# A change to a kernel

A Trainium2 kernel in raw Bass. Each change is traced through the code before it is run; then its result is given, and at the end why.

## The inputs

From the reference program:

~~~python
kernel_name = 'mk_adaln_d2_jaxref_r4_5ddfe7'
~~~

The reference program's inputs, by name, type and shape:

~~~text
L0_attn_x: float32 [16, 512, 256]
L0_attn_Wk: float32 [256, 256]
L0_attn_Wq: float32 [256, 256]
L0_attn_Wv: float32 [256, 256]
L0_attn_Wu: float32 [256, 256]
L0_attn_kln_w: float32 [16]
L0_attn_kln_b: float32 [16]
L0_attn_qln_w: float32 [16]
L0_attn_qln_b: float32 [16]
L0_ffn_w1_w: float32 [1024, 256]
L0_ffn_w1_s: float32 [1024]
L0_ffn_w2_w: float32 [1024, 256]
L0_ffn_w2_s: float32 [1024]
L0_ffn_h1_w: float32 [1024, 1024]
L0_ffn_h1_s: float32 [1024]
L0_ffn_h2_w: float32 [1024, 1024]
L0_ffn_h2_s: float32 [1024]
L0_ffn_w3_w: float32 [256, 1024]
L0_ffn_w3_s: float32 [256]
L0_c: float32 [16, 256]
L0_wmod: float32 [256, 1536]
L1_attn_W_in: float32 [256, 1024]
L1_attn_W_xproj: float32 [512, 96]
L1_attn_W_dt: float32 [64, 512]
L1_attn_b_dt: float32 [512]
L1_attn_A_log: float32 [512, 16]
L1_attn_D: float32 [512]
L1_attn_W_out: float32 [512, 256]
L1_ffn_weight: float32 [256, 256]
L1_ffn_bias: float32 [256]
L1_c: float32 [16, 256]
L1_wmod: float32 [256, 1536]
~~~

## The kernel

This version passes the check below. Parts that the changes do not touch are left out, as marked.

~~~python
from collections import namedtuple
from contextlib import ExitStack
import numpy as np
import concourse.bass as bass
from concourse import mybir
F32 = mybir.dt.float32
F32R = mybir.dt.float32r
I32 = mybir.dt.int32
ALU = mybir.AluOpType
ACT = mybir.ActivationFunctionType
AX = mybir.AxisListType
P = 128
D = 256
DC = D // P
T = 512
TT = T // P
HEADS = 16
HS = D // HEADS
HC = P // HS
HID = 1024
HM = HID // P
# ... lines 22 to 28 left out
QB = 32
BIG = 1.0e30
LN_EPS = 1e-5
# ... lines 32 to 37 stand in the diff
Norm = namedtuple("Norm", "number outs")
Pass = namedtuple("Pass", "b att fin pre ffn nxt first before")
def build(nc, a, y_fm, x2_store=None):
    B = a["x_fm"].shape[0] - 1
    ctx = ExitStack()
    with ctx:
        def sb(name, shape, dt=F32):
            return ctx.enter_context(nc.sbuf_tensor(name, shape, dt))
        def sem(name):
            s = ctx.enter_context(nc.semaphore(name))
            sems.append(s)
            return s
# ... lines 50 to 54 left out
        ident_r = sb("ident_r", [P, P], mybir.dt.bfloat16)
        causal_r = sb("causal_r", [P, P], mybir.dt.bfloat16)
# ... lines 57 to 102 left out
        apart = sb("apart", [P, 3072])
# ... lines 104 to 113 left out
        REST = 7168
# ... lines 115 to 118 left out
        k_ver = part(REST, 2, DC, T)
        q_ver = part(REST + 2048, 2, DC, T)
        probs = [part(REST + 4096 + G_AT[i], 4, G_WIDTH[i]) for i in range(3)]
        v_pad = part(REST + 9216, TT, HEADS, 32)
        row_max = part(REST + 11264, 2, TT, P)
# ... lines 124 to 140 left out
        ps = ctx.enter_context(nc.psum_tensor("ps", [P, 8, 512], F32))
        def bank(i):
            return ps[:, i, :]
        loaded, c_loaded, mod_loaded = sem("loaded"), sem("c_loaded"), sem("mod_loaded")
# ... lines 145 to 150 stand in the diff
        f_mean, f_cent, f_sq, f_var, f_log, f_rstd, f_norm = (
            sem(n) for n in ("f_mean", "f_cent", "f_sq", "f_var", "f_log", "f_rstd", "f_norm"))
        next_mod, next_mean_done, next_cent, next_sq, next_var_done, next_ln, next_rstd_ready, next_norm = (
            sem(n) for n in ("next_mod", "next_mean_done", "next_cent", "next_sq", "next_var_done", "next_ln", "next_rstd_ready", "next_norm"))
        qk_done, v_done, qk_squared, qk_summed, qk_logged, qk_rstd_ready, v_copied, qk_normed = (
            sem(n) for n in ("qk_done", "v_done", "qk_squared", "qk_summed", "qk_logged", "qk_rstd_ready", "v_copied", "qk_normed"))
        pads_clear, ones_set, ver_even, ver_odd = (sem(n) for n in ("pads_clear", "ones_set", "ver_even", "ver_odd"))
        s_done, max_ready, max_turned, q_shifted, st_done, exp_done, p_masked, pv_done = (
            sem(n) for n in ("s_done", "max_ready", "max_turned", "q_shifted", "st_done", "exp_done", "p_masked", "pv_done"))
        o_copied, o_summed, o_logged, o_inverted, o_normed, att_out, att_added = (
# ... lines 161 to 274 left out
        LATER_LOADS = [(wm[1], "wmod1"), (a_rows(), "a_log"), (ffw.rearrange("p a b -> p (a b)"), "ffw")] + [(whole(t), name) for t, name in LATER]
# ... lines 276 to 280 left out
        def copy_modulation(act, i, bk):
            act.activation(mod[i][:, :, 0:B], bank(bk)[:, 0:6 * DC * B].rearrange("p (a b) -> p a b", b=B), ACT.Copy).then_inc(set_act, 1)
# ... lines 283 to 299 left out
        def opening():
            n_opening = 11
            with nc.Block() as block:
# ... lines 303 to 366 left out
                def _(dve):
# ... lines 368 to 377 left out
                    G = DC * 2 * D // HS
                    dve.tensor_reduce(grp, w_h, AX.X, ALU.add).then_inc(set_dve, 1)
                    dve.wait_ge(set_dve, n + 1)
                    dve.tensor_scalar(grp, grp, 1.0 / HS, None, ALU.mult).then_inc(set_dve, 1)
                    dve.wait_ge(set_dve, n + 2)
                    dve.tensor_tensor(w_h, w_h, grp[:, :, None].to_broadcast([P, G, HS]), ALU.subtract).then_inc(set_dve, 1)
                    for p in range(2):
                        dve.tensor_scalar(qkw[:, 4 * p:4 * p + 2], qk_in[:, 0:2], pair_cols[:, p:p + 1], 1.0 / float(np.sqrt(HS)),
                                          ALU.mult, ALU.mult).then_inc(set_dve, 1)
                        dve.tensor_scalar(qkw[:, 4 * p + 2:4 * p + 4], qk_in[:, 2:4], pair_cols[:, p:p + 1], None, ALU.mult).then_inc(set_dve, 1)
                    dve.wait_ge(set_dve, n + 7)
# ... lines 389 to 394 stand in the diff
            pe.wait_ge(mod_loaded, 16)
            for m in ms:
                mm = modulation(pe, 1, m, 6)
            if m == 6 * DC - 1:
                mm.then_inc(set_pe, 1)
        def check_pe(pe, *tiles):
            for t in tiles:
                pe.wait_ge(w_split, t + 1)
                for half in range(2):
                    mm = pe.matmul(bank(5)[0:1, :], ones_col[:, :], unequal[:, t % SLOTS, half * T:(half + 1) * T],
# ... lines 405 to 414 stand in the diff
            gates_of(dve, 1, 2)
            dve.tensor_scalar(a_neg[:, :, :], a_neg[:, :, :], -1.0, None, ALU.mult).then_inc(set_dve, 1)
            dve.tensor_scalar(bdt_neg[:, :], bdt_neg[:, :], -1.0, None, ALU.mult).then_inc(set_dve, 1)
        def feed_dve(dve):
            for i in range(QN):
                quant(dve, ffw, DC * D // QB, set_dve, 12, i)
# ... lines 421 to 427 left out
        def feed_act(act):
            act.wait_ge(set_pe, 2)
            act.activation(wdq[:, :, :], bank(2).rearrange("p (c n) -> p c n", c=DC), ACT.Copy).then_inc(set_act, 1)
# ... lines 431 to 550 left out
        def heads_of(quad):
            return [quad // 2 * HC + 2 * g + quad % 2 for g in range(4)]
# ... lines 553 to 591 left out
        def gpsimd_pass(pool, p):
            b, att, fin, pre, ffn, nxt, first = p.b, p.att, p.fin, p.pre, p.ffn, p.nxt, p.first
            since, k_pre, k_fin, k_ffn = counting(p)
            def clear():
# ... lines 596 to 598 left out
                if att:
                    pool.wait_ge(mid_done, since(mid_done, 0))
                    pool.memset(v_pad.rearrange("p a b c -> p (a b c)"), 0.0).then_inc(pads_clear, 1)
                    pool.memset(row_max.rearrange("p a b c -> p (a b c)"), 0.0).then_inc(pads_clear, 1)
                    pool.wait_ge(pads_clear, since(pads_clear, 1))
                    pool.memset(v_pad[:, :, :, HS:HS + 1], 1.0).then_inc(ones_set, 1)
            def causal_probs(quad, u):
                if att:
                    for j, at in T_GROUPS[u]:
# ... lines 608 to 613 stand in the diff
                    if j >= 1:
                        pool.wait_ge(tail_acc, since(tail_acc, IM * (j - 1) + 2 * h + 2))
                    pool.tensor_tensor(pair_of(acc, h), pair_of(acc, h), pair_of(hb, h), ALU.add).then_inc(tail_acc, 2)
            def head_add(j, h):
# ... lines 618 to 691 left out
            def quant_at(pair, i):
                if fin:
                    quant(pool, xd_rows[:, pair, :, :], PAIR, quantised, since(quantised, QN * pair), i)
            if not first:
# ... lines 696 to 788 left out
                add(11, 0)
# ... lines 790 to 889 stand in the diff
            def pre_mean():
                if pre:
                    pe.wait_ge(rotated, since(rotated, 0))
                    pe.wait_ge(f_cent, since(f_cent, 0))
                    if att:
                        pe.wait_ge(qk_normed, since(qk_normed, 3))
                    pe_mean(pe, xb, k_pre, FB)
            def pre_var():
# ... lines 898 to 902 left out
            def tail_spread(which, j):
# ... lines 904 to 1107 left out
            def fin_mean():
                if fin:
                    pe.wait_ge(out_added, since(out_added, DC))
                    pe_mean(pe, xc, k_fin, FA)
            def fin_var():
                if fin:
                    pe_var(pe, k_fin, FB)
# ... lines 1115 to 1137 left out
            def scores(quad, u):
# ... lines 1139 to 1151 left out
                elif u == 0:
                    pe.wait_ge(q_shifted, since(q_shifted, quad))
                else:
                    pe.wait_ge(exp_done, since(exp_done, 3 * (quad - 1) + u))
                for i, at in S_GROUPS[u]:
                    w = (i + 1) * P
                    for g in range(4):
                        r = slice(32 * g, 32 * g + 32)
                        pe.matmul(bank(g)[:, at:at + w], q_ver[r, p, c, i * P:(i + 1) * P], k_ver[r, p, c, 0:w], start=True, stop=False)
# ... lines 1161 to 1166 stand in the diff
                    if quad >= 1:
                        pe.wait_ge(exp_done, since(exp_done, 3 * quad))
                    for i in range(TT):
                        mm = pe.transpose(bank(0)[:, i * P:(i + 1) * P], row_max[:, quad % 2, i, :], ident[:, :])
                    mm.then_inc(max_turned, 1)
            def scores_turned(quad, u):
# ... lines 1173 to 1187 left out
            def values(quad, u):
# ... lines 1189 to 1203 left out
            def row_sums(quad):
                if att:
                    pe.wait_ge(o_copied, since(o_copied, quad + 1))
                    pe.matmul(bank(4), sum_sel[:, :], o_sb[:, quad, :], start=True, stop=True).then_inc(o_summed, 1)
# ... lines 1208 to 1370 left out
            else:
# ... lines 1372 to 1517 stand in the diff
                    up_low(0, exact)
# ... lines 1519 to 1572 left out
        def scalar_pass(act, p):
            b, att, fin, pre, ffn, nxt, first = p.b, p.att, p.fin, p.pre, p.ffn, p.nxt, p.first
            since, k_pre, k_fin, k_ffn = counting(p)
            def split(*tiles):
                if first:
                    for t in tiles:
                        split_act(act, t)
# ... lines 1580 to 1638 left out
            def ffn_square(c):
                if ffn:
                    act.wait_ge(f_cent, since(f_cent, c + 1))
                    act.activation(ln_s[:, c, :], ln_x[:, c, :], ACT.Square).then_inc(f_sq, 1)
# ... lines 1643 to 1656 left out
            def ffn_round(c):
                ffn_affine(c, h_parts[0], h_rounded)
            def ffn_full(c):
                ffn_affine(c, h_ln, ln_out)
# ... lines 1661 to 1666 left out
            def round_up(n):
                if ffn:
                    act.wait_ge(gated_up, since(gated_up, n + 1))
                    act.activation(hid_a[0][:, n, :], full[n % 4], ACT.Copy).then_inc(up_rounded, 1)
# ... lines 1671 to 1705 left out
            def pre_square():
                if pre:
                    act.wait_ge(hid_split, since(hid_split, 0))
                    act_square(act, k_pre)
            def pre_rstd():
                if pre:
                    act_rstd(act, k_pre, FA)
# ... lines 1713 to 1783 left out
            def copy_bc():
# ... lines 1785 to 1789 left out
            def dt_bias(m):
# ... lines 1791 to 1795 left out
            def softplus():
                if pre:
                    act.wait_ge(dt_min, since(dt_min, IM))
                    act.activation(dt, dt, ACT.Exp, scale=-1.0).then_inc(dt_exp, 1)
                    act.wait_ge(dt_exp, since(dt_exp, 1))
                    act.activation(dt, dt, ACT.Ln, bias=1.0).then_inc(dt_log, 1)
            def exp_probs(quad, u):
                if att:
                    if quad == 0:
                        act.wait_ge(mid_done, since(mid_done, 0))
# ... lines 1806 to 1811 stand in the diff
                    act.wait_ge(pv_done, since(pv_done, 3 * (quad + 1)))
                    act.activation(o_sb[:, quad, :], bank(4), ACT.Copy).then_inc(o_copied, 1)
            def invert_sums(quad):
                if att:
# ... lines 1816 to 1818 left out
                    act.activation(bank(4), o_log, ACT.Exp, scale=-1.0).then_inc(o_inverted, 1)
            def skip(m):
# ... lines 1821 to 1825 left out
            def fin_square():
                if fin:
                    act.wait_ge(hid_split, since(hid_split, 0))
                    act_square(act, k_fin)
            def fin_rstd():
                if fin:
                    act_rstd(act, k_fin, FB)
            def fin_affine():
                if fin:
                    act.wait_ge(mod_ready, since(mod_ready, 2 * att + pre + 2 * fin))
                    act_affine(act, h_ln, k_fin, m2, CB, SB)
            def fin_rows(pair):
# ... lines 1838 to 1854 left out
            def store_y():
                if fin:
                    act.wait_ge(out_ready, since(out_ready, DC))
                    act.dma_start(y_fm[b - 2], xc[:, :, :]).then_inc(stored, 16)
            if not first:
# ... lines 1860 to 2013 left out
                next_square()
                next_rstd()
                next_affine()
                decay(11, 1)
                rotate_b()
                if ffn and not att:
                    feed_act(act)
            else:
                split(0, 1)
# ... lines 2023 to 2199 stand in the diff
            def split(*tiles):
                if first:
                    for t in tiles:
                        split_dve(dve, t)
            def pick_mod():
                dve.wait_ge(ln_out, DC * sum(q.pre + q.fin + q.ffn for q in p.before))
# ... lines 2206 to 2210 left out
                for on, dst, layer, at in picks:
                    if on:
                        src = mod[layer][:, :, at:at + 1] if isinstance(at, int) else mod[layer][:, :, bass.ds(at, 1)]
# ... lines 2214 to 2223 left out
            def pick_next():
# ... lines 2225 to 2229 left out
            def spread():
                return bank(SPREAD)[:, None, :].to_broadcast([P, 2, T])
# ... lines 2232 to 2317 left out
            def ffn_scale(c):
                if ffn:
                    dve.wait_ge(f_rstd, since(f_rstd, 1))
                    dve.tensor_tensor(ln_x[:, c, :], ln_x[:, c, :], bank(4), ALU.mult).then_inc(f_norm, 1)
# ... lines 2322 to 2339 left out
            def next_scale():
                if nxt:
                    dve.wait_ge(next_rstd_ready, since(next_rstd_ready, 1))
                    dve.tensor_tensor(ln_x[:, :, :], ln_x[:, :, :], bcast_c(bank(7)), ALU.mult).then_inc(next_norm, 1)
            def pre_centre():
# ... lines 2345 to 2351 left out
            def pre_scale():
                if pre:
                    dve_scale(dve, k_pre, FA)
            def normalise(i):
                if att:
                    rs = qk_rs[i]
                    dve.wait_ge(qk_rstd_ready, since(qk_rstd_ready, i + 1))
                    dve.tensor_tensor(rs, bank(QK_BANK[i]), rs, ALU.mult).then_inc(qk_normed, 1)
            def find_max(quad, u):
                if att:
                    p = quad % 2
                    dve.wait_ge(s_done, since(s_done, 3 * quad + u + 1))
                    if quad == 0 and u == 0:
                        dve.wait_ge(pads_clear, since(pads_clear, 2))
                    for i, at in S_GROUPS[u]:
# ... lines 2367 to 2372 stand in the diff
                    dve.wait_ge(max_turned, since(max_turned, quad + 1))
                    dve.tensor_tensor(q_ver[:, p, c, :], q_ver[:, p, c, :], bank(0), ALU.add).then_inc(q_shifted, 1)
            def weigh(quad):
                if att:
                    dve.wait_ge(o_inverted, since(o_inverted, quad + 1))
                    dve.tensor_tensor(o_sb[:, quad, :], o_sb[:, quad, :], bank(4), ALU.mult).then_inc(o_normed, 1)
# ... lines 2379 to 2384 left out
            def split_bc():
# ... lines 2386 to 2388 left out
            def clip_dt():
# ... lines 2390 to 2392 left out
            def out_add(m):
# ... lines 2394 to 2398 left out
            def fin_centre():
                if fin:
                    dve_centre(dve, xc, k_fin, FA)
            def fin_scale():
                if fin:
                    dve_scale(dve, k_fin, FB)
# ... lines 2405 to 2415 left out
            if not first:
# ... lines 2417 to 2559 left out
                next_scale()
                times_b(11, 1)
                times_c(11, 0)
                ffn_add(0)
                ffn_add(1)
                scan(11, 1)
                times_c(11, 1)
            else:
# ... lines 2568 to 2737 stand in the diff
                def _(sp):
# ... lines 2739 to 3057 left out
                    def skip(m):
                        act.activation(skips[m], bank(m % 2), ACT.Identity, scale=d_skip[:, m:m + 1]).then_inc(skip_ready, 1)
# ... lines 3060 to 3062 left out
                    def copy_bc():
                        act.wait_ge(tail_c, TAIL)
                        act.activation(rows_bc, bank(4), ACT.Copy).then_inc(xd_copied, 1)
                    def dt_bias(m):
                        act.wait_ge(dt_done, m + 1)
                        act.activation(step[:, m, :], bank(m % 2), ACT.Relu, bias=bdt_neg[:, m:m + 1], scale=-1.0).then_inc(dt_min, 1)
# ... lines 3069 to 3073 left out
                    def gate_silu(m):
                        act.wait_ge(z_done, m + 1)
                        act.activation(z_last[:, m, :], bank(m), ACT.Silu).then_inc(z_ready, 1)
# ... lines 3077 to 3210 left out
                    def split_bc():
                        dve.wait_ge(xd_copied, 2)
                        dve.tensor_tensor(rows_bc[BC2:P, :], bank(4)[BC2:P, :], rows_bc[BC2:P, :].bitcast(F32), ALU.subtract).then_inc(xd_split, 1)
                    def clip_dt(h):
                        dve.wait_ge(dt_log, h + 1)
                        dve.tensor_scalar(pair_of(step, h), pair_of(step, h), 0.001, 0.1, ALU.max, ALU.min).then_inc(dt_ready, 1)
# ... lines 3217 to 3403 left out
~~~

## The check

Each version is built for the chip and then run in the instruction-level simulator with its race detector on. The run must end, and the outputs must be finite and agree with the reference within bounds. A version can fail by a data race, a semaphore race, a deadlock, NaN or inf, wrong values, a read of memory that it has not written, or a refusal by the build. The simulator fills memory that was never written with NaN and refuses most reads of bytes that still belong to an earlier tile. The race detector takes semaphore waits and drains, with what follows from them, as order. Queue order serves between TensorE's matmuls and transposes, except in the row-tile case below; on another engine it does not order a compute instruction's write after an earlier compute instruction's read, whatever the distance. It also counts as data races, when nothing orders them, two engines on one PSUM bank and 32-partition quadrant, reads included; two matmuls from different row tiles of one tiling mode into one bank and quadrant; and two Pool instructions in which different Q7 cores both read or both write the same 16 partitions, the cores being counted from each operand's start partition. A wait on an engine's compute instruction covers its earlier compute instructions. Most reads of SBUF or PSUM bytes last written under another tensor's name are refused, padding included.

## Change 1, to the kernel above

~~~diff
--- before.py
+++ after.py
@@ -32,6 +32,9 @@
 QUADS = 4
 S_GROUPS = [[(3, 0)], [(2, 0), (0, 384)], [(1, 0)]]
 T_GROUPS = [[(0, 0)], [(1, 0), (3, 384)], [(2, 0)]]
+S_ALONE = [(0, 1, 2), (0, 1, 2), (0, 2, 1), (0, 2, 1)]
+T_ALONE = [(0, 1, 2), (2, 0, 1), (2, 0, 1), (2, 0, 1)]
+V_ALONE = [(0, 1, 2), (0, 2, 1), (0, 2, 1), (0, 2, 1)]
 G_WIDTH = [512, 512, 256]
 G_AT = [0, 2048, 4096]
 SA, CA, GA, SB, CB, GB = (DC * i for i in range(6))
@@ -145,6 +148,7 @@
         set_pe, set_act, set_dve, set_pool = (sem(f"set_{e}") for e in ("pe", "act", "dve", "pool"))
         x_loaded = sem("x_loaded")
         stored = sem("stored")
+        two_done = sem("two_done")
         mod_ready = sem("mod_ready")
         ln_mean, ln_cent, ln_sq, ln_var, ln_log, ln_rstd, ln_norm, ln_out = (
             sem(n) for n in ("ln_mean", "ln_cent", "ln_sq", "ln_var", "ln_log", "ln_rstd", "ln_norm", "ln_out"))
@@ -389,6 +393,16 @@
                     for p in range(2):
                         dve.tensor_tensor(qkw[:, 4 * p + 3:4 * p + 4], qkw[:, 4 * p + 3:4 * p + 4], pair_cols[:, 2 + p:3 + p], ALU.add).then_inc(set_dve, 1)
                     dve.wait_ge(set_dve, n + 9)
+        def scored(quad, u):
+            return 3 * quad + S_ALONE[quad].index(u) + 1
+        def expd(quad, u):
+            return 3 * quad + T_ALONE[quad].index(u) + 1
+        def valued(quad, u):
+            return 3 * quad + V_ALONE[quad].index(u) + 1
+        def masked(quad, u):
+            order = T_ALONE[quad]
+            return 4 * quad + sum(len(T_GROUPS[v]) for v in order[:order.index(u) + 1])
+        pair_banks = ps[:, 6:8, :].rearrange("p a (b w) -> p b a w", b=2)
         unequal = hb.rearrange("p a t -> p (a t)").bitcast(mybir.dt.bfloat16).rearrange("p (n c) -> p n c", c=HM * P)
         SLOTS = 8
         def later_pe(pe, *ms):
@@ -405,10 +419,11 @@
                                    start=(t == 0 and half == 0), stop=(t == FT - 1 and half == 1))
                 mm.then_inc(w_measured, 1)
         def later_act(act):
+            act.wait_ge(set_pe, 1)
+            copy_modulation(act, 1, 6)
+        def later_exp(act):
             act.wait_ge(loaded, 16 * (N_LATER - 1))
             act.activation(a_rows(), a_rows(), ACT.Exp).then_inc(set_act, 1)
-            act.wait_ge(set_pe, 1)
-            copy_modulation(act, 1, 6)
         def later_dve(dve):
             dve.wait_ge(set_act, 2)
             scales_of(dve, 1)
@@ -608,6 +623,11 @@
                         pool.wait_ge(exp_done, since(exp_done, 3 * quad + u + 1))
                         blk = probs[u][:, :, at:at + P]
                         pool.affine_select(blk, blk, [[0, 4], [1, P]], ALU.is_ge, 0.0, base=0, channel_multiplier=-1).then_inc(p_masked, 1)
+            def mask_alone(quad, u):
+                for j, at in T_GROUPS[u]:
+                    pool.wait_ge(exp_done, expd(quad, u))
+                    blk = probs[u][:, :, at:at + P]
+                    pool.affine_select(blk, blk, [[0, 4], [1, P]], ALU.is_ge, 0.0, base=0, channel_multiplier=-1).then_inc(p_masked, 1)
             def tail_add(j, h):
                 if fin:
                     pool.wait_ge(tail_y, since(tail_y, IM * j + 2 * h + 2))
@@ -790,100 +810,18 @@
                 add(11, 1)
             else:
                 clear()
-                tail_times(0)
-                tail_add(0, 0)
-                tail_add(0, 1)
-                tail_times(1)
-                tail_add(1, 0)
-                tail_add(1, 1)
-                causal_probs(0, 0)
-                tail_times(2)
-                causal_probs(0, 1)
-                causal_probs(0, 2)
-                tail_add(2, 0)
-                tail_add(2, 1)
-                tail_times(3)
-                causal_probs(1, 0)
-                tail_add(3, 0)
-                gate_out(0)
-                tail_add(3, 1)
-                gate_out(1)
-                causal_probs(1, 1)
-                make_u(0)
-                make_u(1)
-                head_times(0)
-                causal_probs(1, 2)
-                causal_probs(2, 0)
-                head_add(0, 0)
-                causal_probs(2, 1)
-                head_add(0, 1)
-                quant_at(0, 3)
-                causal_probs(2, 2)
-                causal_probs(3, 0)
-                quant_at(0, 12)
-                causal_probs(3, 1)
-                quant_at(1, 3)
-                causal_probs(3, 2)
-                quant_at(1, 12)
-                head_add(1, 0)
-                head_times(1)
-                head_add(1, 1)
-                times_b(2, 3)
-                split_h(0)
-                split_h(1)
-                add(2, 0)
-                split_hid(0)
-                times_b(3, 3)
-                add(2, 1)
-                split_hid(1)
-                split_hid(2)
-                split_hid(3)
-                split_hid(4)
-                split_hid(5)
-                split_hid(6)
-                split_hid(7)
-                times_b(4, 3)
-                add(3, 0)
-                split_hid(8)
-                add(3, 1)
-                split_hid(9)
-                times_b(5, 3)
-                add(4, 0)
-                add(4, 1)
-                split_hid(10)
-                times_b(6, 3)
-                split_hid(11)
-                add(5, 0)
-                split_hid(12)
-                add(5, 1)
-                split_hid(13)
-                split_hid(14)
-                times_b(7, 3)
-                split_hid(15)
-                add(6, 0)
-                add(6, 1)
-                split_hid(16)
-                add(7, 0)
-                times_b(8, 3)
-                add(7, 1)
-                split_hid(17)
-                add(8, 0)
-                add(8, 1)
-                times_b(9, 3)
-                times_b(10, 3)
-                split_hid(18)
-                split_hid(19)
-                split_hid(20)
-                add(9, 0)
-                split_hid(21)
-                split_hid(22)
-                split_hid(23)
-                add(9, 1)
-                add(10, 0)
-                add(10, 1)
-                times_b(11, 3)
-                add(11, 0)
-                add(11, 1)
+                mask_alone(0, 0)
+                mask_alone(0, 1)
+                mask_alone(0, 2)
+                mask_alone(1, 2)
+                mask_alone(1, 0)
+                mask_alone(1, 1)
+                mask_alone(2, 2)
+                mask_alone(2, 0)
+                mask_alone(2, 1)
+                mask_alone(3, 2)
+                mask_alone(3, 0)
+                mask_alone(3, 1)
         def tensor_pass(pe, p):
             b, att, fin, pre, ffn, nxt, first = p.b, p.att, p.fin, p.pre, p.ffn, p.nxt, p.first
             since, k_pre, k_fin, k_ffn = counting(p)
@@ -1161,6 +1099,73 @@
                     for g in range(4):
                         mm = pe.matmul(bank(g)[:, at + i * P:at + w], ident_r[:, :], causal_r[:, :], start=False, stop=True)
                 mm.then_inc(s_done, 1)
+            def scores_alone(quad, u):
+                c, p = quad // 2, quad % 2
+                apart = u == 2 and quad >= 1
+                if u == 0:
+                    pe.wait_ge((ver_even, ver_odd)[p], 2 * c + 2)
+                if quad == 0:
+                    if u:
+                        pe.wait_ge(max_ready, u)
+                elif u == 0:
+                    pe.wait_ge(q_shifted, quad)
+                elif u == 1:
+                    pe.wait_ge(exp_done, expd(quad - 1, 0))
+                elif quad == 1:
+                    pe.wait_ge(qk_normed, 4)
+                    pe.wait_ge(set_act, 1)
+                else:
+                    pe.wait_ge(exp_done, expd(quad - 1, 2))
+                for i, at in S_GROUPS[u]:
+                    w = (i + 1) * P
+                    to = [pair_banks[:, g // 2, g % 2, 0:w] if apart else bank(g)[:, at:at + w] for g in range(4)]
+                    for gs in ((0, 1), (2, 3)) if apart else ((0, 1, 2, 3),):
+                        if apart and gs[0]:
+                            pe.wait_ge(two_done, 2 * quad - 1)
+                        for g in gs:
+                            r = slice(32 * g, 32 * g + 32)
+                            pe.matmul(to[g], q_ver[r, p, c, i * P:(i + 1) * P], k_ver[r, p, c, 0:w], start=True, stop=False)
+                        for g in gs:
+                            mm = pe.matmul(to[g][:, i * P:w], ident_r[:, :], causal_r[:, :], start=False, stop=True)
+                        if apart and gs[0] == 0:
+                            mm.then_inc(two_done, 1)
+                mm.then_inc(s_done, 1)
+            def turned_alone(quad, u):
+                c, p = quad // 2, quad % 2
+                apart = u == 2 and quad >= 1
+                if u == T_ALONE[quad][0]:
+                    pe.wait_ge(q_shifted, quad + 1)
+                if not apart:
+                    if u < 2 and quad + 1 < QUADS:
+                        pe.wait_ge(max_ready, scored(quad + 1, u))
+                    elif u == 1:
+                        pe.wait_ge(exp_done, expd(quad, 0))
+                    elif u == 2:
+                        pe.wait_ge(exp_done, expd(quad, 1))
+                for j, at in T_GROUPS[u]:
+                    w = T - j * P
+                    for g in range(4):
+                        r = slice(32 * g, 32 * g + 32)
+                        to = pair_banks[:, g // 2, g % 2, 0:w] if apart else bank(g)[:, at:at + w]
+                        if apart and g == 2:
+                            mm.then_inc(two_done, 1)
+                            pe.wait_ge(two_done, 2 * quad)
+                        mm = pe.matmul(to, k_ver[r, p, c, j * P:(j + 1) * P], q_ver[r, p, c, j * P:T], start=True, stop=True)
+                mm.then_inc(st_done, 1)
+            def values_alone(quad, u):
+                pe.wait_ge(p_masked, masked(quad, u))
+                if u == 0:
+                    if quad >= 1:
+                        pe.wait_ge(o_normed, quad)
+                    else:
+                        pe.wait_ge(v_copied, 2)
+                        pe.wait_ge(ones_set, 1)
+                for j, at in T_GROUPS[u]:
+                    w = T - j * P
+                    for g, h in enumerate(heads_of(quad)):
+                        mm = pe.matmul(bank(4)[32 * g:32 * g + 32, j * P:T], v_pad[:, j, h, :], probs[u][:, g, at:at + w],
+                                       start=(j == 0), stop=(j == (2 if quad == 0 else 3)))
+                mm.then_inc(pv_done, 1)
             def turn_max(quad):
                 if att:
                     pe.wait_ge(max_ready, since(max_ready, 3 * (quad + 1)))
@@ -1372,146 +1377,88 @@
                 project(0)
                 project(1)
                 head_var(0)
-                tail_spread(0, 0)
                 head_var(1)
                 project(2)
-                scores(0, 0)
+                scores_alone(0, 0)
                 head_var(2)
                 project(3)
-                if first:
-                    check_pe(pe, 0, 1)
-                scores(0, 1)
+                check_pe(pe, 0)
+                scores_alone(0, 1)
                 head_var(3)
-                pre_mean()
                 project_v(0)
-                tail_spread(1, 0)
-                if first:
-                    check_pe(pe, 2)
-                scores(0, 2)
+                check_pe(pe, 1)
+                scores_alone(0, 2)
                 project_v(1)
-                if first:
-                    check_pe(pe, 3)
+                check_pe(pe, 2)
                 turn_max(0)
-                tail_spread(0, 1)
-                if first:
-                    check_pe(pe, 4)
-                scores(1, 0)
-                if first:
-                    later_pe(pe, 0, 1, 2)
-                pre_var()
-                if first:
-                    check_pe(pe, 5)
-                scores_turned(0, 0)
-                tail_spread(1, 1)
-                scores(1, 1)
-                if first:
-                    later_pe(pe, 3, 4, 5)
-                tail_spread(0, 2)
-                if first:
-                    check_pe(pe, 6, 7, 8)
-                scores_turned(0, 1)
-                tail_spread(1, 2)
-                in_proj(0)
-                in_proj(1)
-                scores(1, 2)
-                if first:
-                    later_pe(pe, 6, 7, 8)
-                in_proj(2)
-                if first:
-                    check_pe(pe, 9, 10)
-                scores_turned(0, 2)
-                values(0, 0)
-                values(0, 1)
+                check_pe(pe, 3)
+                scores_alone(1, 0)
+                check_pe(pe, 4, 5)
+                turned_alone(0, 0)
+                later_pe(pe, 0, 1, 2)
+                scores_alone(1, 1)
+                later_pe(pe, 3, 4, 5)
+                turned_alone(0, 1)
+                later_pe(pe, 6, 7, 8)
+                turned_alone(0, 2)
+                later_pe(pe, 9, 10, 11)
+                scores_alone(1, 2)
+                values_alone(0, 0)
+                check_pe(pe, 6)
                 turn_max(1)
-                tail_spread(0, 3)
-                values(0, 2)
-                if first:
-                    check_pe(pe, 11, 12)
-                scores(2, 0)
-                if first:
-                    later_pe(pe, 9, 10, 11)
+                values_alone(0, 1)
+                scores_alone(2, 0)
+                turned_alone(1, 2)
+                values_alone(0, 2)
+                check_pe(pe, 7, 8)
+                turned_alone(1, 0)
                 row_sums(0)
-                in_proj(3)
-                if first:
-                    check_pe(pe, 13)
-                scores_turned(1, 0)
-                x_proj()
-                tail_spread(1, 3)
-                scores(2, 1)
-                dt_proj(0)
-                dt_proj(1)
-                dt_proj(2)
-                if first:
-                    check_pe(pe, 14, 15)
-                scores_turned(1, 1)
-                dt_proj(3)
-                scores(2, 2)
-                if first:
-                    check_pe(pe, 16)
-                values(1, 0)
-                head_spread(0, 0)
-                if first:
-                    check_pe(pe, 17)
-                scores_turned(1, 2)
-                out_proj(0)
+                scores_alone(2, 2)
+                check_pe(pe, 9)
+                scores_alone(2, 1)
+                turned_alone(1, 1)
+                check_pe(pe, 10)
+                values_alone(1, 0)
+                values_alone(1, 2)
+                check_pe(pe, 11)
                 turn_max(2)
-                values(1, 1)
-                if first:
-                    check_pe(pe, 18)
-                scores(3, 0)
-                out_proj(1)
-                if first:
-                    check_pe(pe, 19)
-                scores_turned(2, 0)
-                fin_mean()
-                head_spread(1, 0)
-                scores(3, 1)
-                values(1, 2)
-                fin_var()
-                if first:
-                    check_pe(pe, 20, 21)
-                scores_turned(2, 1)
+                scores_alone(3, 0)
+                check_pe(pe, 12)
+                turned_alone(2, 2)
+                values_alone(1, 1)
+                turned_alone(2, 0)
+                check_pe(pe, 13)
                 row_sums(1)
-                scores(3, 2)
-                fin_turn(0)
-                head_spread(0, 1)
-                scores_turned(2, 2)
+                scores_alone(3, 2)
+                scores_alone(3, 1)
+                check_pe(pe, 14)
+                turned_alone(2, 1)
+                check_pe(pe, 15)
+                values_alone(2, 0)
+                values_alone(2, 2)
+                check_pe(pe, 16)
                 turn_max(3)
-                values(2, 0)
-                scores_turned(3, 0)
-                values(2, 1)
-                values(2, 2)
-                scores_turned(3, 1)
+                turned_alone(3, 2)
+                turned_alone(3, 0)
+                values_alone(2, 1)
+                check_pe(pe, 17, 18)
+                turned_alone(3, 1)
                 row_sums(2)
-                fin_turn(1)
-                scores_turned(3, 2)
-                head_spread(1, 1)
+                check_pe(pe, 19)
+                values_alone(3, 0)
+                values_alone(3, 2)
+                check_pe(pe, 20)
                 att_proj(0, 0)
                 att_proj(0, 1)
-                values(3, 0)
-                values(3, 1)
-                values(3, 2)
-                row_sums(3)
                 att_proj(1, 0)
                 att_proj(1, 1)
-                gate_in(0)
+                values_alone(3, 1)
+                check_pe(pe, 21)
                 att_proj(2, 0)
                 att_proj(2, 1)
+                row_sums(3)
                 att_proj(3, 0)
                 att_proj(3, 1)
-                fin_back(0)
-                fin_back(1)
-                ffn_mean(0)
-                ffn_mean(1)
-                gate_in(1)
-                ffn_var(0)
-                ffn_var(1)
-                spread(0, 2)
-                fin_ff(0)
-                gate_in(2)
-                spread(1, 2)
-                fin_ff(1)
-                gate_in(3)
                 def feed_forward(exact):
                     up_high(0, exact)
                     up_high(1, exact)
@@ -1806,6 +1753,14 @@
                     act.wait_ge(st_done, since(st_done, 3 * quad + u + 1))
                     if quad >= 1:
                         act.wait_ge(pv_done, since(pv_done, 3 * (quad - 1) + u + 1))
+                    act.activation(probs[u], ps[:, 0:4, 0:G_WIDTH[u]], ACT.Exp).then_inc(exp_done, 1)
+            def exp_alone(quad, u):
+                act.wait_ge(st_done, expd(quad, u))
+                if quad >= 1:
+                    act.wait_ge(pv_done, valued(quad - 1, u))
+                if u == 2 and quad >= 1:
+                    act.activation(probs[u].rearrange("p (b a) w -> p b a w", b=2), pair_banks, ACT.Exp).then_inc(exp_done, 1)
+                else:
                     act.activation(probs[u], ps[:, 0:4, 0:G_WIDTH[u]], ACT.Exp).then_inc(exp_done, 1)
             def copy_out(quad):
                 if att:
@@ -2023,177 +1978,58 @@
                 square(0)
                 square(1)
                 head_rstd(0)
-                copy_tail(0)
                 head_rstd(1)
                 even_version(0)
                 even_version(1)
                 square(2)
                 odd_version(0)
                 split(2)
-                tail_decay(0, 0, 1, 2, 3)
                 head_rstd(2)
                 odd_version(1)
                 square(3)
-                odd_version(2)
                 split(3)
                 head_rstd(3)
+                copy_v(0)
                 even_version(2)
-                copy_v(0)
-                split(4, 5)
-                tail_decay(1, 0, 1, 2, 3)
-                copy_tail(1)
-                pre_square()
+                split(4)
                 copy_v(1)
-                split(6, 7, 8)
-                pre_rstd()
-                exp_probs(0, 0)
-                split(9, 10, 11)
-                tail_decay(2, 0, 1, 2, 3)
-                copy_tail(2)
-                pre_affine()
-                exp_probs(0, 1)
-                split(12)
-                copy_xp(0)
-                exp_probs(0, 2)
+                split(5)
+                odd_version(2)
+                exp_alone(0, 0)
+                split(6, 7)
+                exp_alone(0, 1)
+                later_act(act)
+                exp_alone(0, 2)
+                even_version(3)
+                split(8, 9)
                 odd_version(3)
-                even_version(3)
-                split(13)
-                copy_tail(3)
-                copy_xp(1)
+                exp_alone(1, 2)
                 copy_out(0)
-                split(14, 15, 16)
-                copy_xp(2)
-                tail_decay(3, 0, 1)
-                copy_xp(3)
-                tail_decay(3, 2, 3)
-                exp_probs(1, 0)
+                split(10)
+                exp_alone(1, 0)
                 invert_sums(0)
-                split(17, 18)
-                copy_xd()
-                copy_bc()
-                dt_bias(0)
-                dt_bias(1)
-                dt_bias(2)
-                exp_probs(1, 1)
+                split(11, 12)
+                exp_alone(1, 1)
+                split(13, 14)
+                exp_alone(2, 2)
+                copy_out(1)
+                split(15)
+                exp_alone(2, 0)
+                invert_sums(1)
+                split(16, 17)
+                exp_alone(2, 1)
+                split(18)
+                exp_alone(3, 2)
+                exp_alone(3, 0)
+                copy_out(2)
                 split(19)
-                dt_bias(3)
-                softplus()
-                copy_head(0)
-                exp_probs(1, 2)
-                split(20, 21)
-                head_decay(0, 0, 1)
-                skip(0)
-                exp_probs(2, 0)
-                skip(1)
-                skip(2)
-                skip(3)
-                fin_square()
-                head_decay(0, 2, 3)
-                copy_out(1)
-                fin_rstd()
-                exp_probs(2, 1)
-                invert_sums(1)
-                fin_affine()
-                head_decay(1, 0, 1)
-                fin_rows(0)
-                exp_probs(2, 2)
-                head_decay(1, 2, 3)
-                copy_head(1)
-                exp_probs(3, 0)
-                copy_out(2)
-                if first:
-                    later_act(act)
-                exp_probs(3, 1)
+                exp_alone(3, 1)
                 invert_sums(2)
-                fin_rows(1)
-                exp_probs(3, 2)
+                split(20)
+                split(21)
                 copy_out(3)
-                copy_z(0)
                 invert_sums(3)
-                ffn_square(0)
-                ffn_square(1)
-                fin_cols()
-                copy_z(1)
-                copy_b(2)
-                ffn_rstd()
-                ffn_round(0)
-                ffn_round(1)
-                ffn_full(0)
-                ffn_full(1)
-                gate_silu(2)
-                gate_silu(3)
-                decay(2, 0)
-                gate_silu_copied()
-                up_gate(0)
-                decay(2, 1)
-                fin_bias(0)
-                up_gate(1)
-                round_up(0)
-                up_gate(2)
-                copy_b(3)
-                fin_bias(1)
-                decay(3, 0)
-                up_gate(3)
-                round_up(1)
-                round_up(2)
-                up_gate(4)
-                round_up(3)
-                round_up(4)
-                up_gate(5)
-                copy_b(4)
-                up_gate(6)
-                decay(3, 1)
-                round_up(5)
-                up_gate(7)
-                round_up(6)
-                round_up(7)
-                decay(4, 0)
-                gelu(0)
-                store_y()
-                decay(4, 1)
-                gelu(1)
-                copy_b(5)
-                decay(5, 0)
-                gelu(2)
-                copy_b(6)
-                gelu(3)
-                decay(5, 1)
-                decay(6, 0)
-                gelu(4)
-                gelu(5)
-                decay(6, 1)
-                copy_b(7)
-                gelu(6)
-                decay(7, 0)
-                gelu(7)
-                decay(7, 1)
-                copy_b(8)
-                decay(8, 0)
-                gelu(8)
-                gelu(9)
-                decay(8, 1)
-                gelu(10)
-                copy_b(9)
-                decay(9, 0)
-                gelu(11)
-                decay(9, 1)
-                copy_b(10)
-                gelu(12)
-                gelu(13)
-                decay(10, 0)
-                gelu(14)
-                decay(10, 1)
-                gelu(15)
-                copy_b(11)
-                rotate_c()
-                next_square()
-                decay(11, 0)
-                next_rstd()
-                decay(11, 1)
-                next_affine()
-                rotate_b()
-                if ffn and not att:
-                    feed_act(act)
+                later_exp(act)
         def vector_pass(dve, p):
             b, att, fin, pre, ffn, nxt, first = p.b, p.att, p.fin, p.pre, p.ffn, p.nxt, p.first
             since, k_pre, k_fin, k_ffn = counting(p)
@@ -2367,6 +2203,19 @@
                         cols = row_max[:, p, i, :].rearrange("p (g r) -> p g r", r=32)[:, :, HS * (1 - p)]
                         ins = dve.tensor_reduce(cols, ps[:, 0:4, at:at + (i + 1) * P], AX.X, ALU.max, negate=True)
                     ins.then_inc(max_ready, 1)
+            def max_alone(quad, u):
+                p = quad % 2
+                dve.wait_ge(s_done, scored(quad, u))
+                if quad == 0 and u == 0:
+                    dve.wait_ge(pads_clear, 2)
+                for i, at in S_GROUPS[u]:
+                    cols = row_max[:, p, i, :].rearrange("p (g r) -> p g r", r=32)[:, :, HS * (1 - p)]
+                    if u == 2 and quad >= 1:
+                        cols = cols.rearrange("p (b a) -> p b a", b=2)
+                        ins = dve.tensor_reduce(cols, pair_banks, AX.X, ALU.max, negate=True)
+                    else:
+                        ins = dve.tensor_reduce(cols, ps[:, 0:4, at:at + (i + 1) * P], AX.X, ALU.max, negate=True)
+                ins.then_inc(max_ready, 1)
             def shift_q(quad):
                 if att:
                     c, p = quad // 2, quad % 2
@@ -2568,170 +2417,50 @@
                 split(0, 1)
                 normalise(0)
                 normalise(1)
-                tail_in(0, 0)
                 pick_mod()
-                find_max(0, 0)
-                tail_scan(0, 0)
+                max_alone(0, 0)
                 normalise(2)
                 split(2)
-                find_max(0, 1)
+                max_alone(0, 1)
+                normalise(3)
                 split(3)
-                tail_scan(0, 1)
-                tail_out(0, 0)
-                find_max(0, 2)
+                max_alone(0, 2)
                 split(4)
-                tail_out(0, 1)
                 shift_q(0)
-                pre_centre()
-                normalise(3)
                 split(5)
-                find_max(1, 0)
-                split(6, 7, 8)
-                tail_in(1, 0)
-                tail_scan(1, 0)
-                pre_scale()
-                tail_scan(1, 1)
-                tail_out(1, 0)
-                tail_out(1, 1)
-                find_max(1, 1)
-                split(9, 10)
-                tail_in(2, 0)
-                tail_scan(2, 0)
-                tail_out(2, 0)
-                find_max(1, 2)
-                split(11, 12)
-                tail_scan(2, 1)
-                tail_out(2, 1)
+                max_alone(1, 0)
+                split(6)
+                max_alone(1, 1)
+                split(7)
+                max_alone(1, 2)
                 shift_q(1)
+                split(8)
+                max_alone(2, 0)
+                split(9)
+                max_alone(2, 2)
+                weigh(0)
+                max_alone(2, 1)
+                split(10, 11)
+                shift_q(2)
+                split(12)
+                max_alone(3, 0)
                 split(13)
-                tail_in(3, 0)
-                find_max(2, 0)
-                split(14, 15)
-                tail_scan(3, 0)
-                tail_scan(3, 1)
-                tail_out(3, 0)
-                split_bc()
-                find_max(2, 1)
-                split(16)
-                tail_out(3, 1)
-                weigh(0)
+                max_alone(3, 2)
+                split(14)
+                weigh(1)
+                max_alone(3, 1)
+                split(15, 16)
+                shift_q(3)
                 split(17)
-                find_max(2, 2)
                 split(18)
-                clip_dt()
-                shift_q(2)
+                weigh(2)
                 split(19)
-                out_add(0)
-                find_max(3, 0)
-                split(20, 21)
-                head_in(0, 0)
-                out_add(1)
-                head_scan(0, 0)
-                fin_centre()
-                head_out(0, 0)
-                find_max(3, 1)
-                head_scan(0, 1)
-                fin_scale()
-                head_out(0, 1)
-                find_max(3, 2)
-                quant_at(0, 0, 1, 2)
-                weigh(1)
-                shift_q(3)
-                quant_at(0, 4, 5, 6, 7, 8, 9, 10, 11)
-                head_in(1, 0)
-                quant_at(1, 0, 1, 2)
-                weigh(2)
-                if first:
-                    later_dve(dve)
-                quant_at(1, 4, 5, 6, 7, 8, 9, 10, 11)
-                pick_next()
-                head_scan(1, 0)
+                split(20)
+                split(21)
                 weigh(3)
-                head_out(1, 0)
+                later_dve(dve)
                 att_add(0)
                 att_add(1)
-                ffn_centre(0)
-                ffn_centre(1)
-                head_scan(1, 1)
-                head_out(1, 1)
-                ffn_scale(0)
-                ffn_scale(1)
-                times_b(2, 0)
-                ff_add(0)
-                times_b(2, 1)
-                ff_add(1)
-                scan(2, 0)
-                times_c(2, 0)
-                gate_up(0)
-                scan(2, 1)
-                gate_up(1)
-                times_c(2, 1)
-                gate_up(2)
-                times_b(3, 0)
-                gate_up(3)
-                times_b(3, 1)
-                gate_up(4)
-                scan(3, 0)
-                gate_up(5)
-                times_c(3, 0)
-                gate_up(6)
-                times_b(4, 0)
-                gate_up(7)
-                if ffn and not att:
-                    feed_dve(dve)
-                times_b(4, 1)
-                scan(3, 1)
-                scan(4, 0)
-                times_c(3, 1)
-                scan(4, 1)
-                times_c(4, 0)
-                times_b(5, 0)
-                times_b(5, 1)
-                times_c(4, 1)
-                scan(5, 0)
-                times_b(6, 0)
-                times_b(6, 1)
-                times_c(5, 0)
-                scan(5, 1)
-                times_c(5, 1)
-                scan(6, 0)
-                scan(6, 1)
-                times_b(7, 0)
-                times_c(6, 0)
-                scan(7, 0)
-                times_b(7, 1)
-                times_c(6, 1)
-                scan(7, 1)
-                times_c(7, 0)
-                times_b(8, 0)
-                times_b(8, 1)
-                times_c(7, 1)
-                scan(8, 0)
-                scan(8, 1)
-                times_c(8, 0)
-                times_b(9, 0)
-                times_c(8, 1)
-                times_b(9, 1)
-                scan(9, 0)
-                times_c(9, 0)
-                scan(9, 1)
-                times_c(9, 1)
-                times_b(10, 0)
-                times_b(10, 1)
-                scan(10, 0)
-                scan(10, 1)
-                times_c(10, 0)
-                times_c(10, 1)
-                next_centre()
-                times_b(11, 0)
-                times_b(11, 1)
-                ffn_add(0)
-                scan(11, 0)
-                times_c(11, 0)
-                next_scale()
-                scan(11, 1)
-                ffn_add(1)
-                times_c(11, 1)
         def run(passes):
             with nc.Block() as block:
                 @block.sync
~~~

### Trace

1. Hunks in order.
   - Constants `S_ALONE`, `T_ALONE`, `V_ALONE` give a per-quad order of u.
   - New semaphore `two_done`.
   - Helpers `scored`, `expd`, `valued`, `masked`; the view `pair_banks` over banks 6 and 7.
   - `later_act` is split: copy of modulation first, `later_exp` for `a_rows()` last.
   - Pool gains `mask_alone`; its first-pass branch shrinks to twelve masks.
   - TensorE gains `scores_alone`, `turned_alone`, `values_alone`; its first-pass list is rewritten.
   - ScalarE gains `exp_alone`; VectorE gains `max_alone`; both lists are rewritten.

2. Shape of `pair_banks`. `ps[:, 6:8, :]` is [128, 2, 512]; `"p a (b w) -> p b a w"` with b=2 gives [128, b, a, 256]. `pair_banks[:, g // 2, g % 2, 0:w]` puts g=0 in bank 6 low, g=1 in bank 7 low, g=2 in bank 6 high, g=3 in bank 7 high. For u=2, `S_GROUPS[2]` is (1, 0), w=256; `T_GROUPS[2]` is (2, 0), w=256. Both fill the half exactly. `probs[2]` has shape 4 x 256, and `"p (b a) w -> p b a w"` gives g = 2b + a, matching. The max reads [p, b, a, 256] along X into [p, b, a] columns, also matching. The merge of b and a is never required.

3. Accumulation bits and row tiles. Rows `32 * g` give row tiles 0 to 3. In the apart form g=0 and g=2 share bank 6, g=1 and g=3 share bank 7. Is the pair separated? For scores, the first half's last `mm` increments `two_done`, and `gs[0]` = 2 waits `2 * quad - 1`. For turned, the increment goes on g=1's matmul, then a wait at `2 * quad`. Order by quad: `scores_alone(1, 2)` gives 1, wait 1; `turned_alone(1, 2)` gives 2, wait 2; `scores_alone(2, 2)` gives 3, wait 3; `turned_alone(2, 2)` gives 4; `scores_alone(3, 2)` gives 5; `turned_alone(3, 2)` gives 6. All match. In scores the g=2 start clears bits of bank 6, but g=0's accumulation has closed. The Trainium skill's PSUM page says first_mm clears bits and not data, so g=0's sums stay. The mask matmul is a full 128-row tile followed by a row tile in another bank or behind the wait. In the non-apart branch g uses its own bank.

4. Does `mm.then_inc(two_done, 1)` at g=2 clash with a later increment? The final `mm` is g=3's and gets `st_done`. Distinct instructions, so that closes.

5. `scored`: `s_done` order on PE. Quad 0: 0,1,2. Quad 1: 0,1,2. Quad 2: `scores_alone(2, 0)`, `(2, 2)`, `(2, 1)`. Quad 3: 0,2,1. This equals `S_ALONE`. VectorE's order is 0,1,2; 0,1,2; 0,2,1; 0,2,1, the same.
   Turned order: 0,1,2; 1: 2,0,1; 2: 2,0,1; 3: 2,0,1. ScalarE and Pool match it.
   Values order: 0,1,2; quad 1: 0,2,1; quad 2: 0,2,1; quad 3: 0,2,1. Matches `V_ALONE`.

6. `masked`: `T_GROUPS` lengths are 1,2,1. Quad 1: u=2 gives 5, u=0 gives 6, u=1 gives 8. `values_alone(1, 0)` waits 6, which includes u=2. Correct. Pool masks are in the same order.

7. Values accumulation. Start is on j=0 (u=0), which always comes first. Quad 0 order is j=0; 1,3; 2, so stop at j=2. Others run 0; 2; 1,3, so stop at 3. Correct. The output partitions are separate quadrants of bank 4, rows full.

8. Bank 0-3 reuse on TensorE. `scores_alone(0, 1)` writes bank cols 0:384 and 384:512, waiting `max_ready` 1. `scores_alone(0, 2)` waits 2. `turn_max(0)` waits `max_ready` 3 and writes bank 0. `scores_alone(1, 0)` waits `q_shifted` 1. `turned_alone(0, 0)` waits `max_ready` ≥ `scored(1, 0)` = 4. `scores_alone(1, 1)` waits exp 1. `turned_alone(0, 1)` waits max 5. `turned_alone(0, 2)` is not apart (quad 0), waits `expd(0, 1)` = 2. `scores_alone(1, 2)` uses banks 6 and 7. `turn_max(1)` waits `max_ready` 6 and, by the printed `since(exp_done, 3 * quad)`, exp 3, so bank 0 is free.

9. Quad 2. `scores_alone(2, 0)` waits `q_shifted` 2. `turned_alone(1, 2)` in banks 6/7: who read them last? The max of (1, 2), covered by `q_shifted` 2. `turned_alone(1, 0)` waits `scored(2, 0)` = 7 on max. `scores_alone(2, 2)` waits `expd(1, 2)` = 4: banks 6/7 free. `scores_alone(2, 1)` waits `expd(1, 0)` = 5: banks 0-3 free. `turned_alone(1, 1)` waits `scored(2, 1)` = 9. `turn_max(2)` waits max 9 and exp 6. `turned_alone(2, 2)` is behind `q_shifted` 3. `scores_alone(3, 2)` waits `expd(2, 2)` = 7; `scores_alone(3, 1)` waits `expd(2, 0)` = 8; `turned_alone(2, 1)` waits `scored(3, 1)` = 12. `turn_max(3)` waits exp 9. `turned_alone(3, 0)`: quad 3, u=0, neither branch waits. Its predecessor in banks 0-3 is the turn in bank 0, covered by `q_shifted` 4 taken at u=2. `turned_alone(3, 1)` waits `expd(3, 0)` = 11. Closed.

10. Rival users of banks 6/7 around `scores_alone(1, 2)`. It waits `qk_normed` 4 and `set_act` 1. `later_pe` writes bank 6; `copy_modulation(act, 1, 6)` now is the first `set_act` increment after the opening, if opening counts are relative as before. Previously the a_rows exponential was first and `later_dve` waits 2. The opening also uses `set_act` in omitted lines, yet `later_dve` waits 2, meaning the count begins at 0 for these two or is reset. `feed_act` and `set_pe` 2 follow the same scale. So 1 means the copy. `project_v` banks are covered if `v_copied`: `values_alone(0, 0)` comes after `scores_alone(1, 2)`, so does a `project_v` output in 6/7 need `copy_v`? The ScalarE order has `copy_v(0)`, `copy_v(1)` before `later_act`, so the `set_act` 1 wait covers both. The VectorE normalise reads of `QK_BANK` are covered by `qk_normed` 4.

11. Does `later_pe` overwrite bank 6 too early? Its leading lines wait only on `mod_loaded`; it ran formerly after `scores(1, 0)`, still behind `q_shifted` 1. Formerly `normalise(3)` stood after `shift_q(0)`; now it stands before, so the order is stronger. ScalarE's `copy_v(1)` formerly preceded `exp_probs(0, 0)`. Now `later_pe(0,1,2)` follows `turned_alone(0, 0)`, which waits `max_ready` 4; does anything order `copy_v` before it? If a v bank is 6, the old order had `later_pe(0,1,2)` right after `scores(1, 0)` with the same lack of a wait, earlier still. So the new position is no weaker.

12. Check matmuls in bank 5: tiles 0..21 in order across the PE list: 0;1;2;3;4,5;6;7,8;9;10;11;12;13;14;15;16;17,18;19;20;21. Splits: ScalarE 0..21 and VectorE 0..21, both complete. `unequal` has 8 slots, so a split of tile t needs check t-8 done. ScalarE `split(8, 9)` follows `exp_alone(0, 2)`; PE reaches check 5 before that. `split(13, 14)` needs check 6, issued before `exp_alone(1, 1)`. `split(16, 17)` needs check 9, before `turned(2, 0)`. No cycle.

13. Deadlock through values. `exp_alone(1, 2)` waits `valued(0, 2)` = 3; PE issues `values_alone(0, 2)` after `turned_alone(1, 2)` without needing that exp. `scores_alone(2, 2)` waits it; values(0, 2) is earlier. `copy_out(0)` follows. `row_sums(0)` waits `o_copied` 1, satisfied after exp(1, 2). `values_alone(1, 0)` waits `o_normed` 1: VectorE `weigh(0)` stands after `max_alone(2, 2)`, and needs `invert_sums(0)` after `exp_alone(1, 0)`. PE issued `turned_alone(1, 0)` and `row_sums(0)` before. `exp_alone(2, 2)` waits `valued(1, 2)` = 5; issued before `turn_max(2)`. `copy_out(1)` waits pv 6; PE runs turn_max(2), scores(3, 0), turned(2, 2), then `values_alone(1, 1)`. Turned(2, 2) waits `q_shifted` 3, no exp(2, x). Good. `exp_alone(3, 2)` waits valued 8, PE has it before `turn_max(3)`; `exp_alone(3, 0)` waits valued(2, 0) = 7; `copy_out(2)` waits 9, and `values_alone(2, 1)` follows `turned_alone(3, 0)`. `exp_alone(3, 1)` waits valued(2, 1) = 9. Good. The attention projections (0, x), (1, x) precede `values_alone(3, 1)`: they take quads 0 to 1's `o_sb` presumably, and `att_proj(2)` comes before `row_sums(3)`. Is bank use safe? `att_proj` lines are left out; formerly (0, x) stood before `values(3, 0)`, and (1, x) after `row_sums(3)`. The projection's banks are unseen.

14. `later_dve` waits `set_act` 2 before the rest, and ScalarE's `later_exp` comes after `invert_sums(3)`. VectorE runs `weigh(3)` then `later_dve`; neither ScalarE step needs it. `a_neg` is fed by `a_rows()` perhaps, still behind 2. `att_add` follows. `later_exp` waits `loaded`, whose loads lie on the untouched queue. `a_rows()` may lie in `apart` memory, with its region unseen.

15. Removed calls (tail, pre, fin, ffn, nxt) are conditional on flags false in the first pass, whose `tensor_pass` else-branch served only `first`. Yet `feed_act`/`feed_dve` ran on `ffn and not att`, false there. Could the else-branch serve other passes? The branch is the `else` of `if not first:`, so it is `first` alone. The PE's `feed_forward` definition remains, with calls whose helpers are flag-guarded. `pick_next` and `store_y` are likewise guarded. `mod_ready` comes from `pick_mod`, kept.

16. Row-max buffer: `row_max[:, quad % 2]` for quad 2 is overwritten by `max_alone(2, 0)` after `shift_q(1)`; the turn of quad 0 completed earlier. `q_ver` for u=2 reads: `shift_q(quad)` waits `max_turned`, whose TensorE issue follows all scores of the quad. `even_version(3)`/`odd_version(3)` now sit after `exp_alone(0, 2)`, and `scores_alone(2, 0)` waits `ver_even` 4; scores(3, 0) waits `ver_odd` 4. `turned_alone(1, 2)` comes later on the queue, and `exp_alone(1, 2)` after, so no cycle.

17. Weighing: every order, count and bank hand-off that is printed closes. The riskiest new access is the apart scores write into banks 6 and 7, closed by `pe.wait_ge(set_act, 1)` and `pe.wait_ge(qk_normed, 4)`; the residue is the unseen projection banks. The forecast is a pass.

Verdict before the run: it passes the check (chance of passing: 73 in 100).

### Result

The version passed the check.

## Why change 1 passed

A near version failed with a data race:

~~~text
PsumBankConflict: PSUM bank conflict (core 0): PE WRITE(ps) and the earlier PE WRITE(ps) both use PSUM bank 6, partitions 0-31, and nothing orders them: the earlier instruction is PE instruction #161 and engine PE is only synchronized with PE instructions through #160. PSUM collision: two Tensor Engine matmuls from different row tiles (stationary operands at SBUF partitions 0 and 32, tiling mode 32x128) write the same PSUM bank quadrant (partitions 0-127 and 0-127) without ordering. The PE array runs different row tiles of one tiling mode concurrently; on trn2 this is NRT error 1004 (PSUM_COLLISION) at 4 or more fp32 columns per matmul and silently wrong sums at 1-2 columns.
[cut]
~~~

From that version to this one (the hunks that bear on the fault; 2 others are left out):

~~~diff
--- before.py
+++ after.py
@@ -149,4 +149,5 @@
         x_loaded = sem("x_loaded")
         stored = sem("stored")
+        two_done = sem("two_done")
         mod_ready = sem("mod_ready")
         ln_mean, ln_cent, ln_sq, ln_var, ln_log, ln_rstd, ln_norm, ln_out = (
@@ -402,6 +403,5 @@
             order = T_ALONE[quad]
             return 4 * quad + sum(len(T_GROUPS[v]) for v in order[:order.index(u) + 1])
-        def pair_banks():
-            return ps[:, 6:8, :].rearrange("p a (b w) -> p (a b) w", b=2)
+        pair_banks = ps[:, 6:8, :].rearrange("p a (b w) -> p b a w", b=2)
         unequal = hb.rearrange("p a t -> p (a t)").bitcast(mybir.dt.bfloat16).rearrange("p (n c) -> p n c", c=HM * P)
         SLOTS = 8
@@ -1119,13 +1119,15 @@
                 for i, at in S_GROUPS[u]:
                     w = (i + 1) * P
-                    to = [pair_banks()[:, g, at:at + w] if apart else bank(g)[:, at:at + w] for g in range(4)]
-                    for g in range(4):
-                        r = slice(32 * g, 32 * g + 32)
-                        pe.matmul(to[g], q_ver[r, p, c, i * P:(i + 1) * P], k_ver[r, p, c, 0:w], start=True, stop=False)
-                        if apart:
+                    to = [pair_banks[:, g // 2, g % 2, 0:w] if apart else bank(g)[:, at:at + w] for g in range(4)]
+                    for gs in ((0, 1), (2, 3)) if apart else ((0, 1, 2, 3),):
+                        if apart and gs[0]:
+                            pe.wait_ge(two_done, 2 * quad - 1)
+                        for g in gs:
+                            r = slice(32 * g, 32 * g + 32)
+                            pe.matmul(to[g], q_ver[r, p, c, i * P:(i + 1) * P], k_ver[r, p, c, 0:w], start=True, stop=False)
+                        for g in gs:
                             mm = pe.matmul(to[g][:, i * P:w], ident_r[:, :], causal_r[:, :], start=False, stop=True)
-                    if not apart:
-                        for g in range(4):
-                            mm = pe.matmul(to[g][:, i * P:w], ident_r[:, :], causal_r[:, :], start=False, stop=True)
+                        if apart and gs[0] == 0:
+                            mm.then_inc(two_done, 1)
                 mm.then_inc(s_done, 1)
             def turned_alone(quad, u):
@@ -1145,5 +1147,8 @@
                     for g in range(4):
                         r = slice(32 * g, 32 * g + 32)
-                        to = pair_banks()[:, g, at:at + w] if apart else bank(g)[:, at:at + w]
+                        to = pair_banks[:, g // 2, g % 2, 0:w] if apart else bank(g)[:, at:at + w]
+                        if apart and g == 2:
+                            mm.then_inc(two_done, 1)
+                            pe.wait_ge(two_done, 2 * quad)
                         mm = pe.matmul(to, k_ver[r, p, c, j * P:(j + 1) * P], q_ver[r, p, c, j * P:T], start=True, stop=True)
                 mm.then_inc(st_done, 1)
~~~

The easiest place to break is the packing of four u=2 row-tile matmuls into banks 6 and 7. Each g takes rows `32 * g`, so the four are different row tiles. The code now gives g=0 and g=1 separate banks through `pair_banks[:, g // 2, g % 2, 0:w]` (6 low, 7 low). It holds g=2 and g=3, which return to banks 6 and 7, behind `pe.wait_ge(two_done, 2 * quad - 1)` in the scores and `pe.wait_ge(two_done, 2 * quad)` in the turned scores. The increments run 1 to 6 over quads 1 to 3, one before each wait.

The near version used `"p a (b w) -> p (a b) w"`: index g put g=0 and g=1 both in bank 6, with no wait between them. Its message names bank 6, row tiles at partitions 0 and 32, mode 32x128. That fits g=0 and g=1. Whether they belong to `scores_alone` or `turned_alone` is not named; in the turned form they are adjacent, in the scores form a mask matmul lies between.

The deciding rule is in the message and in the Trainium skill's PSUM page: different row tiles of one tiling mode may not write one bank and quadrant unordered. Queue order does not serve there.

On a chip. No chip run of this version is shown, and a pass in the simulator leaves that open.

The trace in hindsight. The forecast was right. Step 3 decided it, with step 2's bank layout: it found the shared banks and counted `two_done` 1 to 6 against each wait. Recounted, `scored`, `expd`, `valued` and `masked` agree with the issue orders.



Step 17 named `set_act` and `qk_normed` as closing the riskiest access; those order the earlier users of banks 6 and 7, while the near run shows the row-tile hand-off that step 3 had closed.

Steps 10, 11, 13, 14 and 15 rested partly on left-out lines or guesses: where `project_v` and `att_proj` write, how `set_act` counts, where `a_rows()` lies, the first pass's flags. The pass settles these for the simulator only.

To carry over. When small matmuls with stationary operands on different 32-row groups are packed into fewer PSUM banks, work out the bank of each g from the view, and require a semaphore wait or an explicit drain between different row tiles of one tiling mode that write the same bank and quadrant.
